# Record rows for the bucketed windows: broadcast per quad on the PE replaced by one transpose per window, a DRAM round trip and broadcast DMA loads, with the schedule moved earlier to suit

A Trainium2 kernel in raw Bass, reviewed for correctness before it was run.

## The reference

~~~python
import numpy as np
import jax
import jax.numpy as jnp
def _softmax(x, axis=-1):
    return jax.nn.softmax(x, axis=axis)
def _gelu(x):
    return jax.nn.gelu(x, approximate=True)
def _silu(x):
    return jax.nn.silu(x)
def _sigmoid(x):
    return jax.nn.sigmoid(x)
def _layernorm(x, axis=-1, eps=1e-05):
    m = jnp.mean(x, axis=axis, keepdims=True)
    v = jnp.var(x, axis=axis, keepdims=True)
    return (x - m) / jnp.sqrt(v + eps)
def _scatter_add(tgt, idx, src, axis=0):
    return tgt.at[idx].add(src)
def _segment_sum(src, seg, n):
    return jax.ops.segment_sum(src, seg, n)
kernel_name = 'mk_gnn_resnorm_d1_gnn_r16_bf87d7'
def setup_inputs(seed: int=0):
    np.random.seed(seed)
    _w = jnp.asarray
    def _rec_inputs():
        import jax
        import jax.numpy as jnp
        _gk = jax.random.key(seed)
        x = 0.0002542 + 0.9999 * jax.random.normal(jax.random.fold_in(_gk, 1), (6250, 128), jnp.float32)
        src = jax.random.randint(jax.random.fold_in(_gk, 2), (100000,), 0, 6250, jnp.int32)
        dst = jnp.minimum((6250 * jax.random.uniform(jax.random.fold_in(_gk, 3), (100000,)) ** 2.0).astype(jnp.int32), 99999)
        _o = jnp.argsort(dst, stable=True)
        src = src[_o]
        dst = dst[_o]
        edge_type_4 = jax.random.randint(jax.random.fold_in(_gk, 12), (100000,), 0, 4, jnp.int32)
        return (x, src, dst, edge_type_4)
    x, src, dst, edge_type_4 = _rec_inputs()
    def _L0_gnn_setup():
        import jax, jax.numpy as jnp
        import numpy as np
        N_NODES = 6250
        N_EDGES = 40000
        D = 128
        N_REL = 4
        N_LAYERS = 3
        def _rgcn_conv(x, edge_index, edge_type, W, root, bias):
            src, dst = (edge_index[0], edge_index[1])
            x_src = x[src]
            out = x @ root + bias
            for r in range(N_REL):
                mask = (edge_type == r).astype(x.dtype)
                s = jax.ops.segment_sum(x_src * mask[:, None], dst, num_segments=N_NODES)
                c = jax.ops.segment_sum(mask, dst, num_segments=N_NODES)
                mean = s / jnp.maximum(c, 1.0)[:, None]
                out = out + mean @ W[r]
            return out
        key = jax.random.key(seed)
        k = jax.random.split(key, 6)
        edge_index = jax.random.randint(k[0], (2, N_EDGES), 0, N_NODES, dtype=jnp.int32)
        edge_type = jax.random.randint(k[1], (N_EDGES,), 0, N_REL, dtype=jnp.int32)
        x_init = jax.random.normal(k[2], (N_NODES, D), dtype=jnp.float32)
        scale = 1.0 / np.sqrt(D)
        weights = jax.random.normal(k[3], (N_LAYERS, N_REL, D, D), dtype=jnp.float32) * scale
        roots = jax.random.normal(k[4], (N_LAYERS, D, D), dtype=jnp.float32) * scale
        biases = jax.random.normal(k[5], (N_LAYERS, D), dtype=jnp.float32) * 0.01
        return {'edge_index': edge_index, 'edge_type': edge_type, 'x_init': x_init, 'weights': weights, 'roots': roots, 'biases': biases}
    _L0_gnn_all = _L0_gnn_setup()
    _L0_gnn_in = {k: v for k, v in _L0_gnn_all.items() if k in ('weights', 'roots', 'biases')}
    del _L0_gnn_all
    return {'x': x, 'src': src, 'dst': dst, 'edge_type_4': edge_type_4, 'L0_gnn_weights': _L0_gnn_in['weights'], 'L0_gnn_roots': _L0_gnn_in['roots'], 'L0_gnn_biases': _L0_gnn_in['biases']}
def reference(x, src, dst, edge_type_4, L0_gnn_weights, L0_gnn_roots, L0_gnn_biases):
    import jax
    import jax.numpy as jnp
    def _L0_gnn_ref(edge_index, edge_type, x_init, weights, roots, biases):
        import jax, jax.numpy as jnp
        import numpy as np
        N_NODES = 6250
        N_EDGES = 40000
        D = 128
        N_REL = 4
        N_LAYERS = 3
        def _rgcn_conv(x, edge_index, edge_type, W, root, bias):
            src, dst = (edge_index[0], edge_index[1])
            x_src = x[src]
            out = x @ root + bias
            for r in range(N_REL):
                mask = (edge_type == r).astype(x.dtype)
                s = jax.ops.segment_sum(x_src * mask[:, None], dst, num_segments=N_NODES)
                c = jax.ops.segment_sum(mask, dst, num_segments=N_NODES)
                mean = s / jnp.maximum(c, 1.0)[:, None]
                out = out + mean @ W[r]
            return out
        x = x_init
        for l in range(N_LAYERS - 1):
            x = _rgcn_conv(x, edge_index, edge_type, weights[l], roots[l], biases[l])
            x = jax.nn.relu(x)
        x = _rgcn_conv(x, edge_index, edge_type, weights[-1], roots[-1], biases[-1])
        return x
    edge_index = jnp.stack([src, dst])
    x = _layernorm(x + _L0_gnn_ref(edge_index, edge_type_4, x, L0_gnn_weights, L0_gnn_roots, L0_gnn_biases), axis=-1)
    return x
_drawn_inputs = setup_inputs
def setup_inputs(seed=0):
    import zlib
    import numpy as np
    out = dict(_drawn_inputs(seed))
    spreads = {}
    factors = {'L0_gnn_biases': 7.639}
    for name, (base, spread) in spreads.items():
        noise = np.random.default_rng([zlib.crc32(name.encode()), seed]).standard_normal(out[name].shape)
        drawn = base * np.exp(spread * noise) if base else spread * noise
        out[name] = jnp.asarray(drawn.astype(out[name].dtype))
    for name, factor in factors.items():
        out[name] = (out[name] * factor).astype(out[name].dtype)
    return out
~~~

## The kernel before

This version passed the check below.

Parts that the change does not touch are left out, as marked.

~~~python
import itertools
import math
import numpy as np
import concourse.bass as bass
import concourse.mybir as mybir
from contextlib import ExitStack
F32 = mybir.dt.float32
I32 = mybir.dt.int32
U8 = mybir.dt.uint8
BF16 = mybir.dt.bfloat16
F16 = mybir.dt.float16
F32R = mybir.dt.float32r
ALU = mybir.AluOpType
ACT = mybir.ActivationFunctionType
AX = mybir.AxisListType
P = 128
D = 128
NR = 4
NL = 3
RW = 1024
FAR = 1000000
EPS = 1e-5
WINDOWS = (5, 13, 15)
DENSE, FOUR, BUCKET = 5, 4, 256
SPAN = 116
START_PE, START_POOL = 185.0, 90.0
STRAIGHT = 3
BANK = 4
REACH = 50, 68, 86, 128
STRIDES = 107, 122, 128
LAG, ENDING, BEHIND, SPREAD, TURN, EASE, ROWS = 12.0, 100.0, 20.0, 10.0, 6.0, 4.0, 1.5
CH, PIECE, TAHEAD, LATER = 4, 2, 4, 2
GATHER = 1.36, 1.25
LAST = 10
# ... lines 35 to 118 left out
def constants(N, E):
    pl = Plan(N, E)
    e = np.arange(P, dtype=np.float32)
    return {
        "c_ident": np.eye(P, dtype=np.float32),
        "c_iota": np.tile(e, (P, 1)),
# ... lines 125 to 128 left out
        "c_odd": np.tile(np.concatenate([odd_rows(c, np.float32) for c in pl.reaches]), (P, 1)),
        "c_odd16": np.tile(np.concatenate([odd_rows(NR * c, np.float16) for c in pl.strides]), (P, 1)),
        "c_irep": np.tile(np.repeat(np.arange(max([P] + [c * pl.NB for _, _, c in pl.win]), dtype=np.float16), 4), (P, 1)),
    }
def schedule(pl, R, first, spare):
    land = 2.5
    NPC = len(pl.pieces)
    NX = -(-pl.NB // 4)
    layers = []
    def cost(li, it):
# ... lines 139 to 143 left out
        if it[0] == "C":
            c, m = pl.win[it[1]][2], len(pl.pieces[it[2]])
            if it[1] in pl.built[li]:
                return m * (0.44 + 0.22 * c), 0.44 * m * c, 1.0 * m
            return m * 0.44, 0.0, 0.4 * m
        if it[0] == "T":
            return 0.3, 0.0, 0.0
        if it[0] in "BD":
            m, half = len(pl.duos[it[2]]), pl.shared[li]
            return (0.23 if it[0] == "B" else 0.46) * m, (0.45 if half else 0.36) * m, (0.3 if half else 0.44) * m
        return {"N": (0.0, 2.0, 0.0), "M": (0.0, 0.0, 0.0), "F": (0.0, 0.7, 0.0), "G": (0.9, 0.6, 0.0)}[it[0]]
    for li in range(NL):
        W, KH, sparse = pl.W[li], pl.KH[li], pl.sparse[li]
        NS = len(sparse)
# ... lines 158 to 174 left out
        for w in range(min(W, pl.D)):
            nxt = bins(w + 1) if w + 1 in pl.binned[li] else []
            many = len(nxt)
            for k in range(NPC):
                if li and w == 0 and k % 2 == 0:
                    dense.append(("X", li, k // 2))
                dense.append(("C", w, k))
                if k == 6 and w:
                    dense.append(("G", w - 1))
                while nxt and (many - len(nxt)) * (NPC - 6) < many * (k + 1):
                    dense.append(nxt.pop(0))
                if k == NPC - 4:
                    dense.append(("M", w))
                    if w + 1 in pl.binned[li]:
                        dense.append(("N", w + 1))
                if k == NPC - 2 and w + 1 == pl.D and w + 1 < W:
                    dense.append(("T", w + 1, 0))
            dense.append(("F", w))
        ND = len(pl.duos)
        for w in range(pl.D, W):
            nxt = bins(w + 1) if w + 1 in pl.binned[li] else []
            many = len(nxt)
            for k in range(ND):
# ... lines 198 to 200 left out
                    dense.append(("T", w + 1, 0))
                dense.append(("B", w, k))
                if k:
                    dense.append(("D", w, k - 1))
                if k == 3:
                    dense.append(("G", w - 1))
                while nxt and (many - len(nxt)) * (ND - 4) < many * (k + 1):
                    dense.append(nxt.pop(0))
                if k == ND - 3:
                    dense.append(("M", w))
                    if w + 1 in pl.binned[li]:
                        dense.append(("N", w + 1))
            dense += [("D", w, ND - 1), ("F", w)]
        dense.append(("G", W - 1))
        pace = max(1.0, (pool + sum(ntile) * gather - start - ENDING) / sum(max(cost(li, it)) for it in dense))
        due = start
        done, late = KH, list(range(KH))
        after = [min([c for c in range(1, W) if pl.need[pl.win[c][0]] > k], default=W) for k in late]
        ready, row_at = [], 0.0
# ... lines 220 to 353 left out
def rgcn_kernel(nc, x, src, dst, typ, weights, roots, biases, c_ident, c_iota, c_tri, c_col, c_need,
                c_most, c_odd, c_odd16, c_irep, out):
    N, E = x.shape[0], src.shape[0]
    pl = Plan(N, E)
    NP, NG, NT, NB, NSL, TH = pl.NP, pl.NG, pl.NT, pl.NB, pl.NSL, pl.TH
    NT4 = NP * 8
    NW = NB * P + P
    NK = NR * N
    R = 9
    NS = 6
    SHEAD = 3
    YS = 4
    NO = 6
    NQ = 2
    AS = 3
    AF = 6
    TB = 3
    NZ = 4
    NPB = 2
    FULL = E // RW
    REST = E - FULL * RW
    EVEN = FULL // 16 * 16
    W = len(pl.win)
    NCH, NPC = len(pl.chunks), len(pl.pieces)
    NX = -(-NB // 4)
# ... lines 379 to 382 left out
    NN = len(sgroups)
# ... lines 384 to 386 left out
    KD = NR * pl.stride[0]
    assert set(pl.stride[:pl.D]) == {pl.stride[0]}
    DN, NKB, NQD, ND = pl.D, pl.NK, len(pl.quads), len(pl.duos)
    CUT = 4 * pl.win[DN - 1][1]
    SPARE = NB * P // 512
    FIRST = R + SPARE
    layers = schedule(pl, R, FIRST, SPARE)
    XT = list(range(4 * pl.win[pl.straight[0]][0], 4 * pl.win[pl.straight[-1]][1]))
    NXT = len(XT)
    xends = [4 * (pl.win[w][1] - pl.win[pl.straight[0]][0]) for w in pl.straight]
    xwin = [sum(j >= n for n in xends) for j in range(NXT)]
    NOX = 4
    XS = (0, 1, 5)
# ... lines 400 to 402 left out
    ta = tv = ny = 0
    for b in range(NX):
        ta += 1
        t_uses.append(("s_tA", ta))
    t_of, lasts = {}, []
    quad_no, duo_no, made = {}, {}, {}
    nd = na = 0
    by_dve = lambda li, it: pl.shared[li] and it[2] % 2 == 0
    for li, items in enumerate(layers):
        for n, it in enumerate(items):
            acc_at[li, n] = acc_total
            if it[0] == "A":
                for j, s in enumerate(it[1]):
# ... lines 416 to 420 left out
            elif it[0] == "C" and it[1] in pl.built[li]:
                for i in pl.pieces[it[2]]:
                    t_of[li, it, i] = len(t_uses)
                    ta += 1
                    t_uses.append(("s_tA", ta))
            elif it[0] == "T":
                t_of[li, it] = len(t_uses)
                quad_no[li, it[1], it[2]] = len(quad_no)
                nd, na = (nd + 1, na) if by_dve(li, it) else (nd, na + 1)
                made[li, it[1], it[2]] = ("s_ot", nd) if by_dve(li, it) else ("s_oa", na)
                t_uses.append(("s_ot", nd) if by_dve(li, it) else ("s_oz", na))
            elif it[0] == "B":
                t_of[li, it] = len(t_uses)
                duo_no[li, it[1], it[2]] = len(duo_no)
                t_uses.append(("s_gv", len(duo_no)))
            elif it[0] in "EY":
                t_of[li, ("E", it[1])] = len(t_uses)
# ... lines 438 to 482 left out
    with ctx:
        sb = lambda name, shape, dt=F32: ctx.enter_context(nc.sbuf_tensor(name, shape, dt))
        ps = lambda name, shape: ctx.enter_context(nc.psum_tensor(name, shape, F32))
        sem = lambda name: ctx.enter_context(nc.semaphore(name))
        ctx.enter_context(nc.allow_non_contiguous_dma("the biases and the rows' edges, one element a partition"))
        Y = [nc.dram_tensor(f"ytab{i}", [NK, D], F32).ap() for i in range(2)]
        h_dram = [x] + [nc.dram_tensor(f"hrows{li}", [N, D], F32).ap() for li in range(1, NL)]
        acc_dram = nc.dram_tensor("acc_dram", [(NB + 1) * P, D], F32).ap()
        NC = -(-(NK + P) // P)
        cnt_dram = nc.dram_tensor("cnt_dram", [NC * P, 1], F32).ap()
        w_dram = [nc.dram_tensor(f"w_dram{w}", [NR, pl.stride[w]], F32).ap() for w in range(W)]
        small_counts = [w > 0 and pl.win[w][2] <= 2 for w in range(DN)]
        a_dram = [nc.dram_tensor(f"a_dram{w}", [P, NB * KD], U8 if small_counts[w] else F16).ap() for w in range(DN)]
        kept = [g for g in range(NG) if g >= min(pl.G1[1:])]
        s_dram = {g: nc.dram_tensor(f"s_dram{g}", [P, 4 * (pl.reach[g] + 1)], F32).ap() for g in kept}
        stores, loads = {}, {}
        for n, (li, g) in enumerate(sgroups):
            if li == 0 and g in s_dram:
                stores[n] = 16 * (1 + sum(m % NS == n % NS for m in stores))
# ... lines 502 to 533 left out
        B = sb("node", [P, NW])
# ... lines 535 to 540 left out
        S = sb("S", [P, slot_at[NS]])
# ... lines 542 to 550 left out
        def weights_of(w):
            a = quarter(w)
            return cinvr[a:a + NR, w // 3, :] if w < DN else wt[a:a + NR, 0, (w - DN) // 3, :]
        cnt = sb("cnt", [NR, P])
        xidx = sb("xidx", [P, NXT], I32)
        nkey, nwc = sb("nkey", [P, NXT]), sb("nwc", [P, NXT])
        recr, reck = sb("recr", [P, NSL], F16), sb("reck", [P, NSL])
        WB = pl.WB
        OH = max(NO * (KD + 2) // 2 + NQ * 2 * P, 2 * 2 * 4 * P)
        PBW = 8 * P + 12 * max(width)
        vsize = max(NR * P + OH + NPB * PBW // 2, 4 * WB + 4 * TH + 4 * (NP + 2) + TH // 2)
        with nc.sbuf_tensor("V", [P, vsize], F32) as V:
            pass
# ... lines 564 to 592 left out
        RX = RW + 2
        early = 10 * RX + (scn + 1) // 2
        room = early + P + 2 * (NP + 2)
        KX = [NR * pl.stride[w] for w in pl.straight]
        tail_at, OX = room + NB * P, max(KX) + 2
        with nc.sbuf_tensor("rows", [P, tail_at + NOX * OX], F32) as U:
# ... lines 599 to 615 left out
        rep_of = lambda i: brep[:, 0:pl.span[i] * pl.parts[pl.phases[i][0]]].rearrange("p (b t) -> p b t", t=pl.span[i])
        xs = sb("xs", [P, 2, NB, D], F32R)
        with nc.sbuf_tensor("afull", [P, AF, PIECE, KD], F32R) as afull:
            pass
        gs = sb("gs", [P, 2, 2 * 2 * D], F32R)
        okb = sb("okb", [P, 6, NR * P + 2], F32R)
        over = 2 * 4 * D + 6 * (NR * P + 2)
        if over < AF * PIECE * KD:
            sb("afull_rest", [P, AF * PIECE * KD - over])
        over = max(over, AF * PIECE * KD)
        aring = sb("aring", [P, AS, CH, KD], F16)
        def counts(w, s):
            if small_counts[w]:
# ... lines 629 to 650 left out
            if j < in_w:
                return V[:, vfree + (j - in_s) * P:vfree + (j - in_s + 1) * P]
            if j < in_t:
                l, r = divmod(j - in_w, NR + 1)
                return wt[:, 1 + l, r, :] if r < NR else rt[:, 1 + l, :]
            return ring[:, ring_of[j] * P:(ring_of[j] + 1) * P]
        tbank = lambda u: (psT + psY)[u % TB]
        banks_of = lambda li, w: psC[pl.second[li][w]]
        names = ("s_e0 s_e1 s_e2 s_k0 s_k1 s_c s_x0 s_x1 s_x2 s_b s_w0 s_w1 s_fill s_idx s_dst s_tot s_prod s_end s_car s_aw s_vio "
                 "s_tp s_tev s_fl s_small s_sm s_st s_xt s_pb s_pc s_pv s_pu "
                 "s_ym s_rm s_yev s_rev s_tA s_tV s_S s_pe s_acc s_fin s_sq s_sd s_no s_v2 s_v3 "
                 "s_mask s_copy s_rep s_bd s_oh s_dn s_fd s_fp s_wd s_mb s_xa s_cv tSP tPE tACT tDVE tPOOL gd gp s_xw s_n1 "
                 "s_bt s_ot s_oa s_oz s_bg s_gv s_ok s_bdn s_xi s_xk s_xz s_xo s_xpe s_xe s_xg").split()
        q = {n: sem(n) for n in names}
        s_ring = [sem(f"s_ring{i}") for i in range(R)]
        s_spare = [sem(f"s_spare{i}") for i in range(SPARE)]
        s_xr = [sem(f"s_xr{i}") for i in range(NXT // 4)]
        s_yd = [sem(f"s_yd{i}") for i in range(YS)]
        s_hd = [sem(f"s_hd{i}") for i in range(YS)]
        s_as = [sem(f"s_as{i}") for i in range(AS)]
        s_so = [sem(f"s_so{i}") for i in range(NS)]
        s_si = [sem(f"s_si{i}") for i in range(NS)]
        s_z = [sem(f"s_z{i}") for i in range(NZ)]
        s_xs = [sem(f"s_xs{i}") for i in range(YS)]
        block = ctx.enter_context(nc.Block())
        base_ap = brow[:].rearrange("a h p -> a (h p)")
        base_col = lambda g: (g % 2) * NP + g // 2
        dview = dst.rearrange("(a e) -> a e", a=1)
        nxt0, nxt1 = min(8, NB - 3), min(20, NB - 2)
        row_parts = lambda m: [(a, b) for a, b in ((0, m // 16 * 16), (m // 16 * 16, m)) if b > a]
# ... lines 681 to 689 left out
        def sum_cols(e, li, it):
            bank, j, count = bank_of[li, it]
            if j == 0 and count:
                e.wait_ge(q["s_acc"], count)
            c = pl.reach[pl.sparse[li][it[1]]] if it[0] == "S" else pl.stride[it[1]]
            return part[bank][:, j * P:j * P + c]
        def t_free(e, u):
            if u >= TB:
                s, count = t_uses[u - TB]
                e.wait_ge(q[s], count)
        def store_y(e, li, k):
            n = y_no[li, k]
# ... lines 702 to 711 left out
        def y_stored(e, li):
            for s in range(YS):
                e.wait_ge(s_yd[s], sum(store_inc(n) for n in range(s, (li + 1) * NB, YS)))
        def h_stored(e, li):
            for s in range(YS):
                e.wait_ge(s_hd[s], sum(store_inc(n) for n in range(s, (li + 1) * NB, YS) if n >= NB))
        def a_view(w, k):
            ks = pl.chunks[k]
            return a_dram[w][:, ks[0] * KD:(ks[-1] + 1) * KD].rearrange("p (i c) -> p i c", c=KD)
        def load_rows(e, t, ap, s):
            e.dma_start(t[0:EVEN, :], ap[0:EVEN * RW].rearrange("(p j) -> p j", j=RW)).then_inc(s, 16)
        def load_tail(e, t, ap, s):
            if FULL > EVEN:
                e.dma_start(t[EVEN:FULL, :], ap[EVEN * RW:FULL * RW].rearrange("(p j) -> p j", j=RW)).then_inc(s, 16)
            if REST:
                e.dma_start(t[FULL:FULL + 1, 0:REST], ap[FULL * RW:E].rearrange("(a j) -> a j", a=1)).then_inc(s, 16)
        N_ROW = 16 * (1 + (FULL > EVEN) + (REST > 0))
        rowcol = dst[0:FULL * RW].rearrange("(p j) -> p j", j=RW)
        def sync_engine(e):
# ... lines 731 to 758 left out
            for k in range(NB):
                store_y(e, 0, k)
            e.wait_ge(q["s_xpe"], in_t)
            e.dma_start(wt[:, 1:3].rearrange("i l r o -> i (l r) o"), weights[1:3].rearrange("l r i o -> i (l r) o")).then_inc(q["s_w1"], 16)
            e.dma_start(rt[:, 1:3], roots[1:3].rearrange("l i o -> i l o")).then_inc(q["s_w1"], 16)
# ... lines 764 to 788 left out
        def sp_fast(e):
            last_piece = {cc: piece_no[li, ("C", w, min(2 * k + 1, NPC - 1))] for (li, w, k), cc in chunk_no.items()}
            def load_chunk(li, w, k):
                cc = chunk_no[li, w, k]
                if cc >= AS:
                    e.wait_ge(q["s_cv"], last_piece[cc - AS] + 1)
                    e.wait_ge(s_as[cc % AS], 16 * (cc // AS))
                e.dma_start(counts(w, cc % AS)[:, 0:len(pl.chunks[k]), :], a_view(w, k)).then_inc(s_as[cc % AS], 16)
# ... lines 797 to 806 left out
                first = g - pl.sparse[0][0]
                e.wait_ge(s_so[first % NS], stores[first])
                if n - NS in stores:
                    e.wait_ge(s_so[n % NS], stores[n - NS])
                e.wait_ge(q["s_pe"], n - NS + 1)
                e.dma_start(slot(n), s_dram[g]).then_inc(s_si[n % NS], 16)
            y_stored(e, 0)
            for n in range(min(YS, NX)):
                x_load(n)
            for li, items in enumerate(layers):
                order = [(w, k) for w in range(min(pl.W[li], DN)) if w not in pl.built[li] for k in range(NCH)]
                if li:
                    before = chunk_no[li, 0, 0]
# ... lines 820 to 856 left out
                for it in items:
# ... lines 858 to 876 left out
                            for b in range(min(NZ - 1, len(lasts))):
                                z_load(b)
                    elif it[0] == "N":
                        w = it[1]
                        e.wait_ge(q["s_n1"], w + 1)
                        e.dma_start(w_dram[w], weights_of(w)[:, 0:pl.stride[w]]).then_inc(q["s_wd"], 16)
                    elif it[0] == "M":
                        w = it[1]
                        f = f_no[li, ("F", w)]
                        e.wait_ge(q["s_wd"], 16 * (w + 1))
                        if f:
                            e.wait_ge(q["s_fp"], f)
                        e.dma_start(ms[:, 0:NR * pl.stride[w]], w_dram[w].rearrange("r c -> (r c)").partition_broadcast(P)).then_inc(q["s_mb"], 16)
                    elif it[0] == "C":
# ... lines 891 to 893 left out
                        if w in pl.built[li] and piece_no[li, it] == last_piece[cc]:
                            e.wait_ge(q["s_cv"], last_piece[cc] + 1)
                            e.dma_start(a_view(w, k), counts(w, cc % AS)[:, 0:len(pl.chunks[k]), :]).then_inc(s_as[cc % AS], 16)
                        while li and order and last_piece[chunk_no[li, 0, 0] + loaded - AS] <= piece_no[li, it] + TAHEAD:
# ... lines 898 to 926 left out
        AHEAD = min(FIRST, sbase[1])
# ... lines 928 to 935 left out
        def gather(e, n):
# ... lines 937 to 939 left out
            elif spare_of(n) is None and taken_by[place_of(n)]:
                e.wait_ge(q["s_xpe"], taken_by[place_of(n)])
            for i, t in enumerate(tiles[g]):
                m = rows_of[t]
# ... lines 944 to 946 left out
        def gpsimd_engine(e):
# ... lines 948 to 954 left out
            e.wait_ge(q["s_fill"], 1)
            e.wait_ge(q["s_xi"], 1)
            for j in range(NXT):
                if ring_of.get(j, headed) < headed:
# ... lines 959 to 1037 left out
        def tensor_engine(e):
# ... lines 1039 to 1055 left out
            NPH = len(pl.phases)
# ... lines 1057 to 1112 left out
        def pe_straight(e, a, b):
            for j in range(a, b):
# ... lines 1115 to 1118 left out
                if first and v > 1:
                    e.wait_ge(q["s_xe"], v - 1)
                if j % 4 == 0:
                    e.wait_ge(s_xr[j // 4], 64)
                e.wait_ge(q["s_xo"], j + 1)
                e.matmul(xbank[v][:, 0:KX[v]], x_row(j), okx[j % NOX][:, 0:KX[v]], start=first, stop=(j == xends[v] - 1)
                         ).then_inc(q["s_xpe"], 1)
        def pe_turned(e, v):
            e.wait_ge(q["s_xe"], v + 1)
            for r in range(NR):
                c = pl.stride[pl.straight[v]]
                last = e.matmul(psRB[:, v * P:v * P + c], wt[:, 0, r, :], xe[v][:, r * c:(r + 1) * c], start=(r == 0), stop=(r == NR - 1))
            last.then_inc(q["s_xg"], 1)
        def pe_fast(e):
            e.wait_ge(q["s_tev"], 4)
# ... lines 1134 to 1136 left out
            for li, items in enumerate(layers):
                for pos, it in enumerate(items):
# ... lines 1139 to 1157 left out
                    elif it[0] == "Y":
                        pe_block(e, li + 1, it[1])
                    elif it[0] == "H":
                        pe_rows(e, li + 1, it[1])
                    elif it[0] == "C":
                        pe_chunk(e, li, it)
                    elif it[0] == "T":
                        pe_spread(e, li, it)
                    elif it[0] == "B":
                        pe_pick(e, li, it)
                    elif it[0] == "D":
                        pe_sums(e, li, it)
                    elif it[0] == "G":
                        f = f_no[li, ("F", it[1])]
# ... lines 1172 to 1184 left out
                        last.then_inc(q["s_fin"], 1)
        def pe_bins(e, w, g):
            a, b, _ = pl.win[w]
            n, v = width[w], g % NPB
            if g == a and w:
                e.wait_ge(q["s_n1"], w)
                li = [li for li in range(NL) if w in pl.binned[li]][0]
                taken = [v for v in range(pl.W[li]) if pl.second[li][v]]
                if taken:
                    e.wait_ge(q["s_fd"], f_no[li, ("F", taken[-1])] + 1)
            e.wait_ge(q["s_pb"], g + 1)
            e.wait_ge(q["s_pv"], g + 1)
            for i in range(4):
# ... lines 1198 to 1204 left out
        def pe_chunk(e, li, it):
# ... lines 1206 to 1217 left out
            def dense(slot, i, t_at, ends):
                m = bw[i]
                a = afull[0:m, slot, i % PIECE, :]
                if built:
                    e.wait_ge(q["s_tA"], t_uses[t_at][1])
                for s in range(2):
                    last = e.matmul(bank[:, 0:KD], xs[0:m, s, i, :], a, start=(i == 0 and s == 0), stop=(i == NB - 1 and s == 1))
                if ends:
                    last.then_inc(q["s_dn"], 1)
            if not built:
                e.wait_ge(q["s_cv"], cc + 1)
                for i in ks:
                    dense(slot, i, None, i == ks[-1])
# ... lines 1231 to 1241 left out
                    dense(*behind.pop(0))
            while kc == NPC - 1 and behind:
                dense(*behind.pop(0))
        def bank_free(e, li, w):
            last = [v for v in range(w) if pl.second[li][v] == pl.second[li][w]]
            e.wait_ge(q["s_fd"], f_no[li, ("F", last[-1])] + 1 if last else wbase[li])
        def pe_spread(e, li, it):
            _, w, k = it
            u = t_of[li, it]
            e.wait_ge(q["s_n1"], w + 1)
            t_free(e, u)
            for j, b in enumerate(pl.quads[k]):
                o = pl.slot0[w] + b
                last = e.matmul(tbank(u)[:, j * P:(j + 1) * P], recr[:, o:o + 1].to_broadcast([P, P]), ident16[:],
                                start=True, stop=True)
            last.then_inc(q["s_bt"], 1)
        def pe_pick(e, li, it):
            _, w, k = it
            u, n = t_of[li, it], quad_no[li, w, k // 2]
            t_free(e, u)
            s, count = made[li, w, k // 2]
            e.wait_ge(q[s], count)
            for j, b in enumerate(pl.duos[k]):
                o = (b % 4) * P
                blocks = [i for i in (2 * b, 2 * b + 1) if i < NB]
                for i in blocks:
                    m = bw[i]
                    last = e.matmul(tbank(u)[:, j * 2 * D:(j + 1) * 2 * D], oT[0:m, n % 2, i % 2, o:o + P], xs[0:m, :, i, :],
                                    start=(i == blocks[0]), stop=(i == blocks[-1]))
            last.then_inc(q["s_bg"], 1)
        def pe_sums(e, li, it):
            _, w, k = it
            n, c = duo_no[li, w, k], NR * pl.stride[w]
            if k == 0:
                bank_free(e, li, w)
            e.wait_ge(q["s_gv"], n + 1)
            e.wait_ge(q["s_ok"], n + 1)
            for j, b in enumerate(pl.duos[k]):
                for s in range(2):
                    o = (2 * j + s) * D
                    last = e.matmul(banks_of(li, w)[:, 0:c], gs[:, n % 2, o:o + D], okb[:, n % 3 * 2 + j, 0:c],
                                    start=(b == 0 and s == 0), stop=(b == NKB - 1 and s == 1))
            last.then_inc(q["s_bdn"], 1)
        def act_out(e, li, k):
            n = y_no[li, k]
# ... lines 1287 to 1294 left out
        def act_rows(e, li, k):
# ... lines 1296 to 1298 left out
            e.activation(B[:, P * k:P * k + bw[k]], psY[1][:, 0:bw[k]], ACT.Identity,
                         bias=bt[:, li:li + 1]).then_inc(q["s_rev"], 1)
        layouts = [(pl.span[i], pl.parts[p[0]]) for i, p in enumerate(pl.phases)]
        fresh = [i for i in range(2, len(layouts)) if layouts[i] != layouts[i - 1]]
        def slot_free(e, n):
            if n > 1:
                last = [v for (l, w, k), v in duo_no.items() if quad_no[l, w, k // 2] == n - 2][-1]
                e.wait_ge(q["s_bg"], last + 1)
        def scalar_engine(e):
            e.dma_start(ident[:], c_ident).then_inc(q["s_c"], 16)
# ... lines 1309 to 1325 left out
            for b in range(NX):
                n = min(4 * P, N - 4 * P * b)
                e.wait_ge(q["s_rm"], min(4 * b + 4, NB))
                e.activation(B[:, 4 * P * b:4 * P * b + n], psY[b % 2][:, 0:n], ACT.Identity,
                             bias=bt[:, 0:1]).then_inc(q["s_rev"], min(4, NB - 4 * b))
            def repeated(i):
                if i > 1:
                    e.wait_ge(q["s_tot"], i)
                m = pl.parts[pl.phases[i][0]]
                e.activation(rep_of(i), iota[:, 0:m].unsqueeze(2).to_broadcast([P, m, pl.span[i]]), ACT.Copy).then_inc(q["s_rep"], 1)
            def copied(i):
                n = pl.span[i] * pl.parts[pl.phases[i][0]]
# ... lines 1338 to 1340 left out
            def x_apart(j):
                if j >= NOX:
                    e.wait_ge(q["s_xpe"], j - NOX + 1)
                k = KX[xwin[j]]
                e.activation(run3(okx[j % NOX][:, 0:k + 1]), keys_of[k // NR], ACT.Abs, bias=nkey[:, j:j + 1]).then_inc(q["s_xz"], 1)
            def x_ones(a, b):
                x_apart(a)
                for j in range(a, b):
                    if j + 1 < b:
                        x_apart(j + 1)
                    e.wait_ge(q["s_xz"], j + 1)
                    o = okx[j % NOX][:, 0:KX[xwin[j]]]
                    e.activation(o, o, ACT.Relu, bias=wc[:, XT[j]:XT[j] + 1], scale=nwc[:, j:j + 1]).then_inc(q["s_xo"], 1)
            def x_out(v):
                e.wait_ge(q["s_xpe"], xends[v])
                e.activation(xe[v], xbank[v][:, 0:KX[v]], ACT.Copy).then_inc(q["s_xe"], 1)
            assert fresh == [2, 3] and len(pl.phases) == 4
            e.wait_ge(q["s_aw"], 1)
            repeated(1)
            e.wait_ge(q["s_xk"], 1)
            x_ones(0, 2)
            copied(1)
# ... lines 1363 to 1375 left out
        def act_fast(e):
# ... lines 1377 to 1382 left out
                for i in range(4):
                    t = 4 * g + i
                    last = e.activation(pbc(v, n)[:, n:2 * n, i], pbe(v, n)[:, :, i], ACT.Copy, scale=val1[:, t:t + 1])
                last.then_inc(q["s_pv"], 1)
            def apart(li, it):
                n, m = quad_no[li, it[1], it[2]], len(pl.quads[it[2]])
                e.wait_ge(q["s_bt"], n + 1)
                slot_free(e, n)
                for b in range(2):
                    last = e.activation(oT[:, n % 2, b, 0:m * P], tbank(t_of[li, it])[:, 0:m * P], ACT.Abs, bias=dumpc[:, 4 + b:5 + b])
                last.then_inc(q["s_oz"], 1)
                e.wait_ge(q["s_oz"], made[li, it[1], it[2]][1])
                e.activation(oT[:, n % 2, 0:2, 0:m * P], oT[:, n % 2, 0:2, 0:m * P], ACT.Relu, bias=dumpc[:, 6:7], scale=-1.0
                             ).then_inc(q["s_oa"], 1)
            values(0)
            lb, spread = 0, None
            for li, items in enumerate(layers):
                order = [it for it in items if it[0] == "C"]
                turned = set()
                def turn(it):
# ... lines 1403 to 1407 left out
                    if n == cbase[li] and dbase[li]:
                        e.wait_ge(q["s_bdn"], dbase[li])
                    e.wait_ge(s_as[cc % AS], 16 * (cc // AS + 1))
                    e.wait_ge(q["s_dn"], n - AF + 1)
                    e.activation(afull[:, n % AF, 0:m, :], counts(it[1], cc % AS)[:, o:o + m, :], ACT.Copy).then_inc(q["s_cv"], 1)
                def handle(it):
                    nonlocal lb
# ... lines 1415 to 1417 left out
                    else:
                        m = len(it[1])
                        e.wait_ge(q["s_sq"], lb + 1)
                        e.activation(sd[:, 0:m], mv[:, 0:m, 1], ACT.Sqrt, bias=epst[:, 0:1]).then_inc(q["s_sd"], 1)
                        lb += 1
                held, widened = None, 0
                for pos, it in enumerate(items):
# ... lines 1425 to 1440 left out
                    elif it[0] == "B":
                        n, m = duo_no[li, it[1], it[2]], len(pl.duos[it[2]])
                        e.wait_ge(q["s_bg"], n + 1)
                        if n > 1:
                            e.wait_ge(q["s_bdn"], n - 1)
                        e.activation(gs[:, n % 2, 0:2 * D * m], tbank(t_of[li, it])[:, 0:2 * D * m], ACT.Copy).then_inc(q["s_gv"], 1)
                        if spread:
                            if not by_dve(*spread):
# ... lines 1449 to 1452 left out
                    elif it[0] == "F" and it[1] + 1 == DN and it[1] + 1 < pl.W[li]:
                        if not by_dve(*spread):
                            e.wait_ge(q["s_dn"], piece_no[li, ("C", it[1], NPC - 1)] + 1)
                            apart(*spread)
                        spread = None
# ... lines 1458 to 1462 left out
                    elif it[0] == "C" and it[1] in pl.built[li]:
# ... lines 1464 to 1469 left out
                        if n >= AF:
                            e.wait_ge(q["s_dn"], n - AF + 1)
                        for j, i in enumerate(pl.pieces[kc]):
                            u = t_of[li, it, i]
                            e.wait_ge(q["s_bd"], of_block[w, i] + c)
                            e.activation(afull[:, n % AF, j, :], tbank(u)[:, 0:KD], ACT.Copy).then_inc(q["s_tA"], 1)
                        if cc >= AS:
                            e.wait_ge(s_as[cc % AS], 16 * (cc // AS))
                        e.wait_ge(q["s_tA"], t_uses[u][1])
                        e.activation(counts(w, cc % AS)[:, half:half + m, :], afull[:, n % AF, 0:m, :], ACT.Copy).then_inc(q["s_cv"], 1)
                if held:
                    handle(held)
        def x_parts(e, it):
# ... lines 1483 to 1485 left out
            if l:
                e.wait_ge(q["s_dn"], cbase[l])
                if dbase[l]:
                    e.wait_ge(q["s_bg"], dbase[l])
            else:
                e.wait_ge(q["s_vio"], 1)
# ... lines 1492 to 1495 left out
        def vector_engine(e):
# ... lines 1497 to 1641 left out
            UNIT = 4096
            e.wait_ge(q["s_e2"], 16 * N_E2)
            e.tensor_scalar(odd, a_typ, 1, None, ALU.bitwise_and)
            H = RW // 2
# ... lines 1646 to 1718 left out
            NPH = len(pl.phases)
# ... lines 1720 to 1749 left out
        def dve_fast(e):
# ... lines 1751 to 1767 left out
            def add(li, sums):
                for i, it in enumerate(sums):
                    g = sgroups[sbase[li] + it[1]][1] if it[0] == "S" else pl.win[it[1]][0]
                    if it[0] == "Z":
                        e.wait_ge(q["s_xg"], len(pl.straight))
                    v = e.value_load(base_ap[0:1, base_col(g):base_col(g) + 1], min_val=0, max_val=NW - P)
                    if i == 0:
# ... lines 1775 to 1826 left out
            def last_stage(b, it):
# ... lines 1828 to 1835 left out
                last.then_inc(q["s_tV"], 1)
                e.wait_ge(q["s_tV"], t_uses[u][1])
                if b:
                    e.wait_ge(q["s_sd"], b)
# ... lines 1840 to 1864 left out
                link(e.tensor_tensor(cnt[:, 0:1], cnt[:, 0:1], cf4[:, g % 2, g // 2:g // 2 + 1], ALU.max))
                link(e.scalar_tensor_tensor(cnt[:], psB[0:NR, 3 * P:4 * P], 1.0, cnt[:], ALU.max, ALU.max))
                link(e.reciprocal(weights_of(w), cnt[:]))
                e.sem_inc(q["s_n1"], 1)
            def compare(li, it):
                n, m = quad_no[li, it[1], it[2]], len(pl.quads[it[2]])
                e.wait_ge(q["s_bt"], n + 1)
                slot_free(e, n)
                for b in range(2):
                    last = e.tensor_scalar(oT[:, n % 2, b, 0:m * P], tbank(t_of[li, it])[:, 0:m * P], dumpc[:, 2 + b:3 + b], None,
                                           ALU.is_equal)
                last.then_inc(q["s_ot"], 1)
            duos = [(w, k) for _, w, k in duo_no]
            def keys(n):
                w, k = duos[n]
                if n > 2:
                    e.wait_ge(q["s_bdn"], n - 2)
                for j, b in enumerate(pl.duos[k]):
                    at = pl.slot0[w] + b
                    c = pl.stride[w]
                    last = e.tensor_scalar(run3(okb[:, n % 3 * 2 + j, 0:NR * c + 1]), keys_of[c], reck[:, at:at + 1], None, ALU.is_equal)
                last.then_inc(q["s_ok"], 1)
            for n in range(SHEAD):
                build(n)
            y_stored(e, 0)
            e.wait_ge(q["s_xpe"], in_w)
            bins(0)
            lb, pending, spread = 0, None, None
            for li, items in enumerate(layers):
                for pos, it in enumerate(items):
# ... lines 1895 to 1904 left out
                    elif it[0] == "P":
                        if it[2] + 1 < pl.G1[-1]:
                            bins(it[2] + 1)
                        ahead(li, pos)
                    elif it[0] == "N":
                        take(it[1])
                    elif it[0] == "C" and it[1] in pl.built[li]:
                        onehots(first_of[it, "end"])
                    elif it[0] == "R":
                        k = it[1]
                        e.wait_ge(q["s_acc"], added(li, pos))
                        b = B[:, P * k:P * k + bw[k]]
                        e.tensor_scalar(b, b, 0.0, None, ALU.max).then_inc(q["s_xt"], 1)
# ... lines 1918 to 1923 left out
                    elif it[0] == "F":
# ... lines 1925 to 1927 left out
                        if w < DN:
                            e.wait_ge(q["s_dn"], piece_no[li, ("C", w, NPC - 1)] + 1)
                        else:
                            e.wait_ge(q["s_bdn"], duo_no[li, w, ND - 1] + 1)
                        e.wait_ge(q["s_mb"], 16 * (f + 1))
                        o = ms[:, 0:NR * pl.stride[w]]
# ... lines 1934 to 2107 left out
_INS = ["x", "src", "dst", "edge_type_4", "L0_gnn_weights", "L0_gnn_roots", "L0_gnn_biases"]
def kernel(**inputs):
# ... lines 2110 to 2115 left out
    for name, a in given.items():
        arrays[f"in_{name}"] = a
        args.append(nc.dram_tensor(f"in_{name}", a.shape, mybir.dt.from_np(a.dtype), kind="ExternalInput").ap())
    o = nc.dram_tensor("out_0", given["x"].shape, F32, kind="ExternalOutput").ap()
# ... lines 2120 to 2123 left out
~~~

## The change

The bucketed windows need each block's record column laid out as a row on every partition. Before, the PE made that row for every quad in every layer that has bucketed windows, with broadcast matmuls into the shared banks. Now a new item "K" turns a window's records once into `psB`, the vector engine copies them to `rect`, and SP stores them in `r_dram`. Each "T" is then only a broadcast load into a ring of three `rowb` slots, plus `rowb_first` for the quad that is loaded while the dense windows still hold `afull`. Bins, "M" and "N" move earlier so that the round trip is hidden.

~~~diff
--- before.py
+++ after.py
@@ -146,9 +146,11 @@
             if it[1] in pl.built[li]:
                 return m * (0.44 + 0.22 * c), 0.44 * m * c, 1.0 * m
             return m * 0.44, 0.0, 0.4 * m
         if it[0] == "T":
-            return 0.3, 0.0, 0.0
+            return 0.0, 0.0, 0.0
+        if it[0] == "K":
+            return 0.1, 0.3, 0.0
         if it[0] in "BD":
             m, half = len(pl.duos[it[2]]), pl.shared[li]
             return (0.23 if it[0] == "B" else 0.46) * m, (0.45 if half else 0.36) * m, (0.3 if half else 0.44) * m
         return {"N": (0.0, 2.0, 0.0), "M": (0.0, 0.0, 0.0), "F": (0.0, 0.7, 0.0), "G": (0.9, 0.6, 0.0)}[it[0]]
@@ -180,14 +182,17 @@
                     dense.append(("X", li, k // 2))
                 dense.append(("C", w, k))
                 if k == 6 and w:
                     dense.append(("G", w - 1))
-                while nxt and (many - len(nxt)) * (NPC - 6) < many * (k + 1):
+                sooner = 4 if w + 1 == pl.D else 0
+                while nxt and (many - len(nxt)) * (NPC - 6 - sooner) < many * (k + 1):
                     dense.append(nxt.pop(0))
-                if k == NPC - 4:
+                if k == NPC - 4 - sooner:
                     dense.append(("M", w))
                     if w + 1 in pl.binned[li]:
                         dense.append(("N", w + 1))
+                if k == NPC - 7 and sooner and w + 1 in pl.binned[li]:
+                    dense.append(("K", w + 1))
                 if k == NPC - 2 and w + 1 == pl.D and w + 1 < W:
                     dense.append(("T", w + 1, 0))
             dense.append(("F", w))
         ND = len(pl.duos)
@@ -203,14 +208,16 @@
                 if k:
                     dense.append(("D", w, k - 1))
                 if k == 3:
                     dense.append(("G", w - 1))
-                while nxt and (many - len(nxt)) * (ND - 4) < many * (k + 1):
+                while nxt and (many - len(nxt)) * (ND - 6) < many * (k + 1):
                     dense.append(nxt.pop(0))
-                if k == ND - 3:
+                if k == ND - 5:
                     dense.append(("M", w))
                     if w + 1 in pl.binned[li]:
                         dense.append(("N", w + 1))
+                if k == ND - 4 and w + 1 in pl.binned[li]:
+                    dense.append(("K", w + 1))
             dense += [("D", w, ND - 1), ("F", w)]
         dense.append(("G", W - 1))
         pace = max(1.0, (pool + sum(ntile) * gather - start - ENDING) / sum(max(cost(li, it)) for it in dense))
         due = start
@@ -405,8 +412,10 @@
         ta += 1
         t_uses.append(("s_tA", ta))
     t_of, lasts = {}, []
     quad_no, duo_no, made = {}, {}, {}
+    read, row_place = [], []
+    NRB = 3
     nd = na = 0
     by_dve = lambda li, it: pl.shared[li] and it[2] % 2 == 0
     for li, items in enumerate(layers):
         for n, it in enumerate(items):
@@ -423,13 +432,14 @@
                     t_of[li, it, i] = len(t_uses)
                     ta += 1
                     t_uses.append(("s_tA", ta))
             elif it[0] == "T":
-                t_of[li, it] = len(t_uses)
                 quad_no[li, it[1], it[2]] = len(quad_no)
                 nd, na = (nd + 1, na) if by_dve(li, it) else (nd, na + 1)
                 made[li, it[1], it[2]] = ("s_ot", nd) if by_dve(li, it) else ("s_oa", na)
-                t_uses.append(("s_ot", nd) if by_dve(li, it) else ("s_oz", na))
+                read.append(("s_ot", nd) if by_dve(li, it) else ("s_oz", na))
+                at = NRB if (it[1], it[2]) == (pl.D, 0) else sum(p < NRB for p in row_place) % NRB
+                row_place.append(at)
             elif it[0] == "B":
                 t_of[li, it] = len(t_uses)
                 duo_no[li, it[1], it[2]] = len(duo_no)
                 t_uses.append(("s_gv", len(duo_no)))
@@ -491,8 +501,9 @@
         NC = -(-(NK + P) // P)
         cnt_dram = nc.dram_tensor("cnt_dram", [NC * P, 1], F32).ap()
         w_dram = [nc.dram_tensor(f"w_dram{w}", [NR, pl.stride[w]], F32).ap() for w in range(W)]
         small_counts = [w > 0 and pl.win[w][2] <= 2 for w in range(DN)]
+        r_dram = {w: nc.dram_tensor(f"r_dram{w}", [pl.parts[w] * P], F16).ap() for w in range(DN, W)}
         a_dram = [nc.dram_tensor(f"a_dram{w}", [P, NB * KD], U8 if small_counts[w] else F16).ap() for w in range(DN)]
         kept = [g for g in range(NG) if g >= min(pl.G1[1:])]
         s_dram = {g: nc.dram_tensor(f"s_dram{g}", [P, 4 * (pl.reach[g] + 1)], F32).ap() for g in kept}
         stores, loads = {}, {}
@@ -553,8 +564,10 @@
             return cinvr[a:a + NR, w // 3, :] if w < DN else wt[a:a + NR, 0, (w - DN) // 3, :]
         cnt = sb("cnt", [NR, P])
         xidx = sb("xidx", [P, NXT], I32)
         nkey, nwc = sb("nkey", [P, NXT]), sb("nwc", [P, NXT])
+        rect = sb("rect", [pl.NK, P], F16)
+        rowb_first = sb("rowb_first", [P, 4 * P], F16)
         recr, reck = sb("recr", [P, NSL], F16), sb("reck", [P, NSL])
         WB = pl.WB
         OH = max(NO * (KD + 2) // 2 + NQ * 2 * P, 2 * 2 * 4 * P)
         PBW = 8 * P + 12 * max(width)
@@ -618,9 +631,10 @@
         with nc.sbuf_tensor("afull", [P, AF, PIECE, KD], F32R) as afull:
             pass
         gs = sb("gs", [P, 2, 2 * 2 * D], F32R)
         okb = sb("okb", [P, 6, NR * P + 2], F32R)
-        over = 2 * 4 * D + 6 * (NR * P + 2)
+        rowb = sb("rowb", [P, NRB, 4 * P], F16)
+        over = 2 * 4 * D + 6 * (NR * P + 2) + NRB * 2 * P
         if over < AF * PIECE * KD:
             sb("afull_rest", [P, AF * PIECE * KD - over])
         over = max(over, AF * PIECE * KD)
         aring = sb("aring", [P, AS, CH, KD], F16)
@@ -653,15 +667,17 @@
             if j < in_t:
                 l, r = divmod(j - in_w, NR + 1)
                 return wt[:, 1 + l, r, :] if r < NR else rt[:, 1 + l, :]
             return ring[:, ring_of[j] * P:(ring_of[j] + 1) * P]
+        spread_rows = lambda n: rowb[:, row_place[n]] if row_place[n] < NRB else rowb_first[:]
+        spread_landed = lambda n: (s_row[row_place[n]], 16 * (1 + row_place[:n].count(row_place[n])))
         tbank = lambda u: (psT + psY)[u % TB]
         banks_of = lambda li, w: psC[pl.second[li][w]]
         names = ("s_e0 s_e1 s_e2 s_k0 s_k1 s_c s_x0 s_x1 s_x2 s_b s_w0 s_w1 s_fill s_idx s_dst s_tot s_prod s_end s_car s_aw s_vio "
                  "s_tp s_tev s_fl s_small s_sm s_st s_xt s_pb s_pc s_pv s_pu "
                  "s_ym s_rm s_yev s_rev s_tA s_tV s_S s_pe s_acc s_fin s_sq s_sd s_no s_v2 s_v3 "
                  "s_mask s_copy s_rep s_bd s_oh s_dn s_fd s_fp s_wd s_mb s_xa s_cv tSP tPE tACT tDVE tPOOL gd gp s_xw s_n1 "
-                 "s_bt s_ot s_oa s_oz s_bg s_gv s_ok s_bdn s_xi s_xk s_xz s_xo s_xpe s_xe s_xg").split()
+                 "s_kt s_kc s_rd s_ot s_oa s_oz s_bg s_gv s_ok s_bdn s_xi s_xk s_xz s_xo s_xpe s_xe s_xg").split()
         q = {n: sem(n) for n in names}
         s_ring = [sem(f"s_ring{i}") for i in range(R)]
         s_spare = [sem(f"s_spare{i}") for i in range(SPARE)]
         s_xr = [sem(f"s_xr{i}") for i in range(NXT // 4)]
@@ -670,8 +686,9 @@
         s_as = [sem(f"s_as{i}") for i in range(AS)]
         s_so = [sem(f"s_so{i}") for i in range(NS)]
         s_si = [sem(f"s_si{i}") for i in range(NS)]
         s_z = [sem(f"s_z{i}") for i in range(NZ)]
+        s_row = [sem(f"s_row{i}") for i in range(NRB + 1)]
         s_xs = [sem(f"s_xs{i}") for i in range(YS)]
         block = ctx.enter_context(nc.Block())
         base_ap = brow[:].rearrange("a h p -> a (h p)")
         base_col = lambda g: (g % 2) * NP + g // 2
@@ -809,8 +826,23 @@
                 if n - NS in stores:
                     e.wait_ge(s_so[n % NS], stores[n - NS])
                 e.wait_ge(q["s_pe"], n - NS + 1)
                 e.dma_start(slot(n), s_dram[g]).then_inc(s_si[n % NS], 16)
+            def rows_in(li, it):
+                _, w, k = it
+                n, m = quad_no[li, w, k], len(pl.quads[k])
+                last = [j for j in range(n) if row_place[j] == row_place[n]]
+                if last:
+                    s, count = read[last[-1]]
+                    e.wait_ge(q[s], count)
+                if (w, k) == (DN, 1):
+                    piece = piece_no[li, ("C", DN - 1, NPC - 1)] + 1
+                    e.wait_ge(q["s_dn"], piece)
+                    if DN - 1 in pl.built[li]:
+                        e.wait_ge(q["s_cv"], piece)
+                e.wait_ge(q["s_rd"], 16 * (w - DN + 1))
+                a = pl.quads[k][0] * P
+                e.dma_start(spread_rows(n)[:, 0:m * P], r_dram[w][a:a + m * P].partition_broadcast(P)).then_inc(spread_landed(n)[0], 16)
             y_stored(e, 0)
             for n in range(min(YS, NX)):
                 x_load(n)
             for li, items in enumerate(layers):
@@ -879,8 +911,14 @@
                     elif it[0] == "N":
                         w = it[1]
                         e.wait_ge(q["s_n1"], w + 1)
                         e.dma_start(w_dram[w], weights_of(w)[:, 0:pl.stride[w]]).then_inc(q["s_wd"], 16)
+                    elif it[0] == "K":
+                        w = it[1]
+                        e.wait_ge(q["s_kc"], w - DN + 1)
+                        e.dma_start(r_dram[w].rearrange("(b p) -> b p", p=P), rect[:]).then_inc(q["s_rd"], 16)
+                    elif it[0] == "T":
+                        rows_in(li, it)
                     elif it[0] == "M":
                         w = it[1]
                         f = f_no[li, ("F", w)]
                         e.wait_ge(q["s_wd"], 16 * (w + 1))
@@ -1160,10 +1198,10 @@
                     elif it[0] == "H":
                         pe_rows(e, li + 1, it[1])
                     elif it[0] == "C":
                         pe_chunk(e, li, it)
-                    elif it[0] == "T":
-                        pe_spread(e, li, it)
+                    elif it[0] == "K":
+                        pe_turn_records(e, it[1])
                     elif it[0] == "B":
                         pe_pick(e, li, it)
                     elif it[0] == "D":
                         pe_sums(e, li, it)
@@ -1187,8 +1225,10 @@
             a, b, _ = pl.win[w]
             n, v = width[w], g % NPB
             if g == a and w:
                 e.wait_ge(q["s_n1"], w)
+                if w > DN:
+                    e.wait_ge(q["s_kc"], w - DN)
                 li = [li for li in range(NL) if w in pl.binned[li]][0]
                 taken = [v for v in range(pl.W[li]) if pl.second[li][v]]
                 if taken:
                     e.wait_ge(q["s_fd"], f_no[li, ("F", taken[-1])] + 1)
@@ -1244,18 +1284,12 @@
                 dense(*behind.pop(0))
         def bank_free(e, li, w):
             last = [v for v in range(w) if pl.second[li][v] == pl.second[li][w]]
             e.wait_ge(q["s_fd"], f_no[li, ("F", last[-1])] + 1 if last else wbase[li])
-        def pe_spread(e, li, it):
-            _, w, k = it
-            u = t_of[li, it]
+        def pe_turn_records(e, w):
+            n, o = pl.NK, pl.slot0[w]
             e.wait_ge(q["s_n1"], w + 1)
-            t_free(e, u)
-            for j, b in enumerate(pl.quads[k]):
-                o = pl.slot0[w] + b
-                last = e.matmul(tbank(u)[:, j * P:(j + 1) * P], recr[:, o:o + 1].to_broadcast([P, P]), ident16[:],
-                                start=True, stop=True)
-            last.then_inc(q["s_bt"], 1)
+            e.matmul(psB[0:n, 2 * P:3 * P], recr[:, o:o + n], ident16[:], start=True, stop=True).then_inc(q["s_kt"], 1)
         def pe_pick(e, li, it):
             _, w, k = it
             u, n = t_of[li, it], quad_no[li, w, k // 2]
             t_free(e, u)
@@ -1385,12 +1419,12 @@
                     last = e.activation(pbc(v, n)[:, n:2 * n, i], pbe(v, n)[:, :, i], ACT.Copy, scale=val1[:, t:t + 1])
                 last.then_inc(q["s_pv"], 1)
             def apart(li, it):
                 n, m = quad_no[li, it[1], it[2]], len(pl.quads[it[2]])
-                e.wait_ge(q["s_bt"], n + 1)
+                e.wait_ge(*spread_landed(n))
                 slot_free(e, n)
                 for b in range(2):
-                    last = e.activation(oT[:, n % 2, b, 0:m * P], tbank(t_of[li, it])[:, 0:m * P], ACT.Abs, bias=dumpc[:, 4 + b:5 + b])
+                    last = e.activation(oT[:, n % 2, b, 0:m * P], spread_rows(n)[:, 0:m * P], ACT.Abs, bias=dumpc[:, 4 + b:5 + b])
                 last.then_inc(q["s_oz"], 1)
                 e.wait_ge(q["s_oz"], made[li, it[1], it[2]][1])
                 e.activation(oT[:, n % 2, 0:2, 0:m * P], oT[:, n % 2, 0:2, 0:m * P], ACT.Relu, bias=dumpc[:, 6:7], scale=-1.0
                              ).then_inc(q["s_oa"], 1)
@@ -1867,12 +1901,12 @@
                 link(e.reciprocal(weights_of(w), cnt[:]))
                 e.sem_inc(q["s_n1"], 1)
             def compare(li, it):
                 n, m = quad_no[li, it[1], it[2]], len(pl.quads[it[2]])
-                e.wait_ge(q["s_bt"], n + 1)
+                e.wait_ge(*spread_landed(n))
                 slot_free(e, n)
                 for b in range(2):
-                    last = e.tensor_scalar(oT[:, n % 2, b, 0:m * P], tbank(t_of[li, it])[:, 0:m * P], dumpc[:, 2 + b:3 + b], None,
+                    last = e.tensor_scalar(oT[:, n % 2, b, 0:m * P], spread_rows(n)[:, 0:m * P], dumpc[:, 2 + b:3 + b], None,
                                            ALU.is_equal)
                 last.then_inc(q["s_ot"], 1)
             duos = [(w, k) for _, w, k in duo_no]
             def keys(n):
@@ -1907,8 +1941,14 @@
                             bins(it[2] + 1)
                         ahead(li, pos)
                     elif it[0] == "N":
                         take(it[1])
+                    elif it[0] == "K":
+                        j = it[1] - DN
+                        e.wait_ge(q["s_kt"], j + 1)
+                        if j:
+                            e.wait_ge(q["s_rd"], 16 * j)
+                        e.tensor_copy(rect[:], psB[0:pl.NK, 2 * P:3 * P]).then_inc(q["s_kc"], 1)
                     elif it[0] == "C" and it[1] in pl.built[li]:
                         onehots(first_of[it, "end"])
                     elif it[0] == "R":
                         k = it[1]
~~~

## The check

The check is the build for the chip, then a run in the instruction-level simulator with its race detector on. The run must end, and the outputs must be finite and agree with the reference within bounds. The ways it can end:

A. it passes
B. a data race: two accesses to the same memory (SBUF, PSUM or DRAM) that nothing orders, a PSUM bank conflict among them
C. a semaphore race: a wait that different increments can meet, or an increment or clear that is not ordered with a wait and can change what the wait sees
D. deadlock or hang: instructions wait on each other for ever, whether the build finds the cycle, the simulator stops, or the run times out
E. NaN or inf turns up in an output or on the way
F. wrong values: finite, but they differ from the reference by more than the check allows
G. a read of memory that was never written or still holds another tile's data, or an access out of bounds
H. the build refuses the kernel: no space, an operand or instruction that the hardware rules do not allow, or a check of the builder such as low-precision accumulation
I. the chip stops the program with an error

## The review, before the run

**Values.** `e.matmul(psB[0:n, 2 * P:3 * P], recr[:, o:o + n], ident16[:], ...)` gives row b, column p = `recr[p, o+b]`. The old broadcast matmul put the same number on every partition. `recr` is already fp16, so `rect` and `rowb` lose nothing. With NB = 49, NK is about 25, so the output is 25 × 128 fp32 in one bank.

**psB.**
- The start flag clears written-bits across the bank in quadrant 0, as the PSUM page of the Trainium skill states, so no bin group may be open.
- "K" follows "N", and the PE waits `s_n1` ≥ w+1, so `take(w)` has read the bank.
- The next window's bins wait `e.wait_ge(q["s_kc"], w - DN)`, which is K(w-1)'s copy.
- If `psC[1]` shares this bank, as the `taken` wait suggests, reuse in the next layer goes through `bank_free` and `wbase`. Those Fs follow K on the vector engine.

**rect and r_dram.** The copy for j > 0 waits `s_rd` ≥ 16·j, so the previous store has read `rect`. SP waits `s_kc` ≥ j+1 before storing, and T waits `s_rd` ≥ 16·(w-DN+1). Only one store is in flight at a time. Each window has its own `r_dram`, so the last layer rereads stable data.

**rowb slots.** `spread_landed` counts 16 per earlier use of the same place. `rows_in` waits for that place's previous reader through `read`: `s_ot` for `compare`, `s_oz` for both Abs passes of `apart`. Each place therefore has one DMA in flight.

**Overlay on afull.**
- gs is 1024 words, okb 3084 and rowb 768, 4876 in all. `afull` is at least 12·428 = 5136, so the overlay fits and later addresses do not move.
- T(DN,0), loaded while dense pieces still run, goes to the separate `rowb_first`.
- T(DN,1), the first `rowb` load of a layer, waits for the last dense piece on `s_dn`, and on `s_cv` where built.
- Going back, ACT's first piece of the next layer waits `s_bdn` ≥ `dbase[li]`. D follows the pick, which waited for `made`, so every `rowb` read is behind it.

**Schedule.** With NPC = 25, bins end by k = 14, "M" and "N" come at 17, "K" at 18 and T(D,0) at 23. With ND = 13, bins end by k = 6, "M" and "N" come at 8 and "K" at 9. The next window's first T sits in unseen lines; the old code needed it after "N" at ND-3, so it should still follow K. K is emitted under the same `binned` test as N, so j counts without gaps.

**PE bank rotation.** T leaves `t_uses` and no longer uses `tbank`. "B" still waits through `t_free` for the use three back.

**Build.** The change adds 1280 bytes per partition outside the overlay and six net semaphores. `r_dram` is sized by `pl.parts[w]` while `rect` has `pl.NK` rows. They must be equal for w ≥ DN, which the text shown does not prove.

**Least trust: the SP queue.** ACT and the vector engine now wait inside "B" for a load that SP issues at "T". A hang needs SP to stop at an earlier Y or output store whose producer is deferred (`held`, `pending`) beyond that "B". Those lines are not shown. `LATER` suggests that SP defers its stores too. Among the visible waits, K needs earlier PE and vector work, T(n) needs the `compare` or `apart` of an earlier T, and M needs the previous window's G. Each points back in item order, so no cycle appears.

Chances: A 68%, B 7%, C 3%, D 10%, E 1%, F 3%, G 2%, H 5%, I 1%.

Forecast: A

## The result

The version passed the check. It also gave the right result on a Trainium2 chip.

## An earlier try

An earlier version of this change failed with a semaphore race:

~~~text
SemaphoreRace: SP (I-1211) waits for semaphore $155 s_wd >= 96, which can be met by SP (I-1146) (incremented it to 96) and also by SP (I-1198) (incremented it to 112): on hardware the wait may pass after either.
~~~

From that version to this one:

~~~diff
--- before.py
+++ after.py
@@ -180,22 +180,22 @@
             for k in range(NPC):
                 if li and w == 0 and k % 2 == 0:
                     dense.append(("X", li, k // 2))
                 dense.append(("C", w, k))
                 if k == 6 and w:
                     dense.append(("G", w - 1))
                 sooner = 4 if w + 1 == pl.D else 0
                 while nxt and (many - len(nxt)) * (NPC - 6 - sooner) < many * (k + 1):
                     dense.append(nxt.pop(0))
-                if k == NPC - 4:
+                if k == NPC - 4 - sooner:
                     dense.append(("M", w))
-                if k == NPC - 4 - sooner and w + 1 in pl.binned[li]:
-                    dense.append(("N", w + 1))
+                    if w + 1 in pl.binned[li]:
+                        dense.append(("N", w + 1))
                 if k == NPC - 7 and sooner and w + 1 in pl.binned[li]:
                     dense.append(("K", w + 1))
                 if k == NPC - 2 and w + 1 == pl.D and w + 1 < W:
                     dense.append(("T", w + 1, 0))
             dense.append(("F", w))
         ND = len(pl.duos)
         for w in range(pl.D, W):
             nxt = bins(w + 1) if w + 1 in pl.binned[li] else []
             many = len(nxt)
@@ -205,22 +205,22 @@
                 elif k == ND - 1 and w + 1 < W:
                     dense.append(("T", w + 1, 0))
                 dense.append(("B", w, k))
                 if k:
                     dense.append(("D", w, k - 1))
                 if k == 3:
                     dense.append(("G", w - 1))
                 while nxt and (many - len(nxt)) * (ND - 6) < many * (k + 1):
                     dense.append(nxt.pop(0))
-                if k == ND - 3:
+                if k == ND - 5:
                     dense.append(("M", w))
-                if k == ND - 5 and w + 1 in pl.binned[li]:
-                    dense.append(("N", w + 1))
+                    if w + 1 in pl.binned[li]:
+                        dense.append(("N", w + 1))
                 if k == ND - 4 and w + 1 in pl.binned[li]:
                     dense.append(("K", w + 1))
             dense += [("D", w, ND - 1), ("F", w)]
         dense.append(("G", W - 1))
         pace = max(1.0, (pool + sum(ntile) * gather - start - ENDING) / sum(max(cost(li, it)) for it in dense))
         due = start
         done, late = KH, list(range(KH))
         after = [min([c for c in range(1, W) if pl.need[pl.win[c][0]] > k], default=W) for k in late]
         ready, row_at = [], 0.0
~~~

## Why

**The order of "M" and "N" decides, and the earlier try shows it.** Both items run on SP and share `s_wd`. "N" for window w stores the weights and adds 16. "M" for window w waits `e.wait_ge(q["s_wd"], 16 * (w + 1))`.

The failing wait was for 96, which is 16·(5+1), so it belongs to M of window 5. The increment to 112 is one store further on, that of N of window 6. In that try "N" was moved ahead of "M" (ND-5 against ND-3, or NPC-8 against NPC-4). SP therefore put window 6's store in flight before it waited for window 5's store, and either could supply the count.

In this version both sit under one condition, `if k == NPC - 4 - sooner:` or `if k == ND - 5:`, with "M" appended first. SP passes the wait for 16·(w+1) before it issues the store that goes beyond it.

**`s_rd` has the same shape and holds.** In the bucketed loop "K" for w+1 is appended at ND-4, so its store can be in flight while later "T" items of window w wait `16 * (w - DN + 1)`. T(w,0) comes before that "K" in item order, and SP has already seen the count there. T(w+1,0) is appended at `k == ND - 1`, after the "K" at ND-4. For the first bucketed window, "K" is at NPC-7 and "T" at NPC-2.

The vector engine's wait for 16·j is safe as well. Store j waits for `s_kc` at j+1, and that comes only from the copy behind the wait. The same chain keeps SP from issuing store j before store j-1 has landed, so a later "T" of window w finds its count already reached.

**DRAM round trip.** The DMA page of the Trainium skill says that sharing a queue does not order a read behind an earlier write, and that the completion semaphore does. Here the broadcast waits on `s_rd`. Without that wait it could read `r_dram` before the store lands (not run).

**rowb slots.** Each place has its own semaphore in `s_row`, and `rows_in` waits for the place's last reader through `read`. A second load of a place cannot raise its count until the reader, which waited for the first load, has finished. One semaphore for all places would have let a later load fill an earlier wait (not run).

**Overlay on afull.** T(DN,0) lands in `rowb_first`, outside the overlay. T(DN,1) waits for `s_dn` and, for built windows, for `s_cv`, because ACT also reads `afull` there to write `counts`. Later loads follow it on SP. SP's printed "C" lines already wait for the same `s_cv` count before storing a built window's last chunk, so this wait appears to repeat an order that SP has.

**psB.** The PE writes the transposed records after `s_n1` reaches w+1, which follows the vector engine's read of the bank in `take`. The next window's bins wait `e.wait_ge(q["s_kc"], w - DN)`. Window w-1 is record window number w-1-DN counted from zero, so its copy brings `s_kc` to exactly w-DN.

**What stays open.** The passing run shows that SP's new waits close no cycle with its Y and output stores, but the lines printed do not prove it. They also do not show whether `psC[1]` and `psB` are one bank, or why `pl.parts[w]` equals `pl.NK`. The accepted build and the right values agree with the latter.

## On a chip

The version also gave the right result on a Trainium2 chip, as the result states, so that run leaves no known gap. That orderings such as the `s_rd` wait hold under other timings rests on the code and the simulator's race detector, since one chip run samples only one timing.

## The review in hindsight

The forecast was right. It was carried by tracing each new buffer to its last reader: `read` for the `rowb` places, `s_dn` and `s_cv` for the overlay, `s_kc` for `psB`. It named the SP queue as the weakest place, and the run ended without a hang.

There is one real gap. The step "bins end by k = 14, "M" and "N" come at 17" gives positions but not which of the two comes first, and `s_wd` is never checked. That order is what the earlier try got wrong. The diff shows `dense.append(("M", w))` above `dense.append(("N", w + 1))` in both loops, and `s_wd` is raised and awaited on one queue, so the point could have been closed by reading.

The `s_rd` check does not have this gap. It found that only one store is in flight at a time: the next copy waits for the previous store, and SP waits for that copy, so the next window's "K" store is issued only after the count of a later "T" wait is reached. T(w,0), earlier on SP, gives the same order. The 3% for a semaphore race was therefore not backed by a check of `s_wd`. The doubt about T's place relative to K concerned lines left out there; the second diff confirms K at ND-4 and T at ND-1.

## What to carry to other kernels

When a change moves a DMA issue earlier in a schedule, list every wait on that DMA's semaphore, on any engine, and for each that needs a smaller count check what orders it, or the landing it waits for, before the moved DMA's issue. The totals can be exact and the wait still be met by the wrong increment, as with `s_wd` at 96 and 112. A wait first met after the later DMA is issued is suspect unless something else orders the earlier landing before that issue, as the `s_kc` chain does for `s_rd`.
